# A change to a kernel

A Trainium2 kernel in Tile for eight cores. Each change is traced through the code before it is run; then its result is given, and at the end why.

## The inputs

From the reference program:

~~~python
kernel_name = 'mk_adaln_d1_jaxref_r8_275196'
~~~

The reference program's inputs, by name, type and shape, before any split over the cores:

~~~text
L0_attn_x: bfloat16 [8, 512, 128]
L0_attn_Wq: bfloat16 [128, 128]
L0_attn_bq: bfloat16 [128]
L0_attn_Wk: bfloat16 [128, 128]
L0_attn_bk: bfloat16 [128]
L0_attn_Wv: bfloat16 [128, 128]
L0_attn_bv: bfloat16 [128]
L0_attn_Wo: bfloat16 [128, 128]
L0_attn_bo: bfloat16 [128]
L0_ffn_gate_w: bfloat16 [8, 128]
L0_ffn_gate_b: bfloat16 [8]
L0_ffn_w1: bfloat16 [8, 128, 176]
L0_ffn_b1: bfloat16 [8, 176]
L0_ffn_w3: bfloat16 [8, 128, 176]
L0_ffn_b3: bfloat16 [8, 176]
L0_ffn_w2: bfloat16 [8, 176, 128]
L0_ffn_b2: bfloat16 [8, 128]
L0_ffn_sw1: bfloat16 [128, 176]
L0_ffn_sb1: bfloat16 [176]
L0_ffn_sw3: bfloat16 [128, 176]
L0_ffn_sb3: bfloat16 [176]
L0_ffn_sw2: bfloat16 [176, 128]
L0_ffn_sb2: bfloat16 [128]
L0_c: bfloat16 [8, 128]
L0_wmod: bfloat16 [128, 768]
~~~

## The kernel

This version passes the check below. Parts that the changes do not touch are left out, as marked.

~~~python
import random
import concourse.bass as bass
import concourse.tile as tile
from concourse import mybir
F = mybir.dt.float32
B = mybir.dt.bfloat16
A = mybir.AluOpType
AF = mybir.ActivationFunctionType
X = mybir.AxisListType.X
PSUM = bass.MemoryType.PSUM
BIG = float(2.0 ** 40)
NEG = -1.0e20
EPS = 1e-5
RSQ8 = float(8.0 ** -0.5)
PEN_S = 0.9
TRIES = 150
PECOLS = 1700.0
PHASE = 2.05
TICK = 3.413
RATE = (1200.0, 2350.0, 1930.0)
PEN_Z = 0.4
PEN_F = 0.8
QD = 0.34
QPEN = 0.5
DK = 0.3
PARTS = [(0, 1), (1, 4)]
ORDER = [3, 2, 15, 14, 13, 12, 11, 10, 9, 8, 1, 7, 0, 6, 5, 4]
PB = False
UNITS = [([0, 2, 3], 1, 100.0, 1.0), ([1], 4, 120.0, 1.0)]
def input_shard_spec():
    return {
        "L0_attn_x": (("core_a", "core_b", "hbm"), None, None),
        "L0_c": (("core_a", "core_b", "hbm"), None),
    }
class Hold:
    def __init__(self, kind):
        self.kind, self.slot = kind, None
class Op:
    pass
INF = float("inf")
HOP = {
    "DVE": {"DVE": 0.13, "ACT": 0.13, "PE": 0.15, "Pool": 0.157},
    "ACT": {"DVE": 0.143, "ACT": 0.15, "PE": 0.175, "Pool": 0.17},
    "PE": {"DVE": 0.198, "ACT": 0.2, "PE": 0.0, "Pool": 0.2},
    "Pool": {"DVE": 0.08, "ACT": 0.08, "PE": 0.125, "Pool": 0.1},
}
class Plan:
    def __init__(self, res):
        self.ops = []
        self.res = res
    def hold(self, kind):
        return Hold(kind)
    def arrival(self, t):
        return t
    def op(self, alts, deps, key, acq=None, rel=None, pen=0.0, tail=0.0):
        o = Op()
        o.pen, o.tail = pen, tail
        o.alts, o.deps, o.key, o.acq, o.rel = alts, list(deps), key, acq, rel
        o.idx = len(self.ops)
        self.ops.append(o)
        return o
    def prepare(self):
        for o in self.ops:
            o.users, o.base = [], 0.0
        for o in self.ops:
            pre = []
            for d in o.deps:
                if isinstance(d, Op):
                    pre.append(d)
                else:
                    o.base = max(o.base, d)
            o.deps = pre
            al = {id(d): d for d in pre}
            for a in o.alts:
                for d in a[3]:
                    al[id(d)] = d
            o.need = len(al)
            for d in al.values():
                d.users.append(o)
    def schedule(self, keys, limit=INF):
        free = {k: [0.0] * n for k, n in self.res.items()}
        eng = {"DVE": 0.0, "ACT": 0.0, "PE": 0.0, "Pool": 0.0}
        need = [o.need for o in self.ops]
        end = [None] * len(self.ops)
        on = [None] * len(self.ops)
        slots = {}
        seq = []
        ready = []
        cols, streak = {}, {}
        def enter(o):
            alts = []
            for i, (e, dur, fn, ex) in enumerate(o.alts):
                t = o.base
                for d in o.deps + ex:
                    t = max(t, end[d.idx] + HOP[on[d.idx]][e])
                alts.append((t, e, dur, o.pen if i else 0.0, i))
            ready.append((keys[o.idx], o.idx, o, alts))
        for o in self.ops:
# ... lines 99 to 101 left out
        while ready:
# ... lines 103 to 106 left out
            for r in ready:
                o = r[2]
                t0 = 0.0
                if o.acq is not None:
                    if o.acq.kind in first:
                        continue
                    first.add(o.acq.kind)
                    t0 = min(free[o.acq.kind])
                    if t0 == INF:
                        continue
                best = None
                for t, e, dur, pen, i in r[3]:
                    t = max(t, t0, eng[e])
                    if best is None or t + dur + pen < best[0]:
                        best = (t + dur + pen, t, e, dur, i)
                cands.append((best[1], r, best))
                low = min(low, best[1])
            if not cands or low > limit:
                return INF, None, None
            _, r, (_, ts, e, dur, i) = next(c for c in cands if c[0] <= low + 0.06)
            ready.remove(r)
# ... lines 128 to 174 left out
def kernel(tc, ins, outs):
    nc = tc.nc
    out = outs[0]
    V, S, G, T, D = nc.vector, nc.scalar, nc.gpsimd, nc.tensor, nc.sync
    ET = mybir.EngineType
    with (
        tc.tile_pool(name="const", bufs=1) as cp,
        tc.tile_pool(name="sp", bufs=1, space=PSUM) as sp,
    ):
        ap = cp
        def ct(shape, dt, name):
            return cp.tile(shape, dt, name=name)
        every = [ct([128, 8, 128 * len(u[0])], B, "every%d" % i) for i, u in enumerate(UNITS)]
        mine = [ct([128, len(u[0]), 128], B, "mine%d" % i) for i, u in enumerate(UNITS)]
# ... lines 189 to 191 left out
        ):
            def row(ap_):
                return ap_.rearrange("(a d) -> a d", a=1)
# ... lines 195 to 236 left out
            psum = {
                "S": [sp.tile([128, 512], F, name="sb%d" % i) for i in range(5)],
                "Z": [sp.tile([128, 512], F, name="zb%d" % i) for i in range(3)],
            }
            plan = Plan({k: len(v) for k, v in psum.items()})
            def bank(h):
                return psum[h.kind][h.slot]
            def one(e):
                return lambda dur, fn, deps, key, **kw: plan.op([(e, dur, fn, [])], deps, key, **kw)
            dv, ac, pe, po = one("DVE"), one("ACT"), one("PE"), one("Pool")
            def either(first, second, deps, key, **kw):
                return plan.op([first + ([],), second + ([],)], deps, key, **kw)
            order = ORDER
            pos = {b_: i for i, b_ in enumerate(order)}
            x_ins = [plan.arrival(t) for t in ((2.45, 3.2) if len(PARTS) > 1 else (2.9,))]
            c_in, wq_in, wk_in, wmod_in, b_in, wv_in, wo_in, row_in, gw_in, ffn_in = [plan.arrival(t) for t in (3.2, 3.7, 4.7, 4.3, 5.1, 5.6, 6.0, 6.5, 7.2, 16.0)]
            idf = ct([128, 128], F, "idf")
# ... lines 254 to 264 left out
            rwT = ct([128, 512], B, "rwT")
            rw = ct([128, 4, 9], B, "rw")
            magic = ct([128, 1], F, "magic")
            vext = ct([128, 4, 4, 33], B, "vext")
            def f_idf():
                G.memset(idf[:], 0.0)
                G.affine_select(out=idf[:], in_=idf[:], compare_op=A.not_equal, fill=1.0, base=0, pattern=[[-1, 128]], channel_multiplier=1)
                G.memset(magic[:], -0.5)
                G.memset(onesb[:], 1.0)
            o_idf = po(1.2, f_idf, [], -200)
            o_idb = dv(0.15, lambda: V.tensor_copy(out=idb[:], in_=idf[:]), [o_idf], -199)
            o_maskg = dv(0.21, lambda: V.tensor_reduce(out=maskg[:], in_=idf[:].rearrange("p (h q) -> p h q", h=16), axis=X, op=A.add), [o_idf], -150)
            o_maskg = po(0.1, lambda: G.tensor_copy(out=maskgb[:], in_=maskg[:]), [o_maskg], -150)
            o_bigi = dv(0.14, lambda: V.tensor_scalar(out=bigi[:], in0=idf[:], scalar1=-BIG, scalar2=None, op0=A.mult), [o_idf], -148)
            def f_caus():
                G.memset(caus[:], NEG)
                G.affine_select(out=caus[:], in_=caus[:], compare_op=A.is_gt, fill=0.0, base=0, pattern=[[1, 128]], channel_multiplier=-1)
            o_caus = po(0.5, f_caus, [o_idf], -198)
            o_bqr = dv(0.34, lambda: V.tensor_copy(out=bqr[:], in_=idf[:].rearrange("p (r q) -> p r q", r=4).unsqueeze(2).to_broadcast([128, 4, 4, 32])), [o_idf], -149)
            def f_onesf():
                G.memset(onesf[:], 1.0)
                G.memset(vext[:], 1.0)
            o_onesf = po(0.6, f_onesf, [o_caus], -150)
            cw = [ct([128, 1], F, "cw%d" % k) for k in range(3)]
            scb = ct([128, 2, 128], B, "scb")
            hs = plan.hold("S")
            o = pe(0.1, lambda: T.matmul(bank(hs)[:, 0:1], lhsT=crow[:], rhs=onesb[0:1, 0:1], start=True, stop=True), [c_in, o_idf], -181, acq=hs)
            o = ac(0.1, lambda: S.activation(cw[0][:], bank(hs)[:, 0:1], AF.Exp, scale=-1.0), [o], -180)
            def f_silu():
                V.tensor_scalar(out=cw[0][:], in0=cw[0][:], scalar1=1.0, scalar2=None, op0=A.add)
                V.reciprocal(out=cw[1][:], in_=cw[0][:])
                V.tensor_tensor(out=cw[2][:], in0=cw[1][:], in1=bank(hs)[:, 0:1], op=A.mult)
                V.tensor_copy(out=scb[:, 0, :], in_=cw[2][:].to_broadcast([128, 128]))
                V.tensor_tensor(out=scb[:, 1, :], in0=cw[2][:].to_broadcast([128, 128]), in1=scb[:, 0, :], op=A.subtract)
            o_scb = dv(1.1, f_silu, [o], -192, rel=hs)
            hm_ = plan.hold("S")
            modc = ct([128, 4], F, "modc")
            def f_modc():
                for i, j in enumerate((0, 3, 1, 4)):
                    for k in range(2):
                        T.matmul(bank(hm_)[:, i:i + 1], lhsT=wmod[:, 128 * j:128 * j + 128], rhs=scb[:, k, 0:1], start=(i == 0 and k == 0), stop=True, skip_group_check=True)
            o = pe(0.3, f_modc, [o_scb, wmod_in], -177, acq=hm_)
            def f_modc2():
                V.tensor_copy(out=modc[:, 0:2], in_=bank(hm_)[:, 0:2])
                V.tensor_scalar(out=modc[:, 2:4], in0=bank(hm_)[:, 2:4], scalar1=1.0, scalar2=None, op0=A.add)
            o_modc = dv(0.15, f_modc2, [o], -176, rel=hm_)
            hg = plan.hold("S")
            modbc = ct([128, 2, 128], F, "modbc")
            def f_modb():
                for i, j in enumerate((2, 5)):
                    for k in range(2):
                        T.matmul(bank(hg)[:, 128 * i:128 * i + 128], lhsT=scb[:, k, :], rhs=wmod[:, 128 * j:128 * j + 128], start=(i == 0 and k == 0), stop=True, skip_group_check=True)
            o = pe(0.3, f_modb, [o_scb, wmod_in], -100, acq=hg)
            o = ac(0.27, lambda: S.copy(modbc[:].rearrange("p k d -> p (k d)"), bank(hg)[:, 0:256]), [o], -90, rel=hg)
            late = []
            pg = ct([128, 2, 128], F, "pg")
            ng = ct([128, 2, 128], F, "ng")
            g1 = po(0.4, lambda: G.tensor_scalar(out=pg[:], in0=modbc[:], scalar1=0.0, scalar2=1.0, op0=A.is_ge, op1=A.mult), [o], 2)
            late.append(g1)
            g2 = po(0.4, lambda: G.tensor_scalar(out=ng[:], in0=modbc[:], scalar1=0.0, scalar2=1.0, op0=A.is_lt, op1=A.mult), [o], 2)
            late.append(g2)
            g1 = dv(0.33, lambda: V.scalar_tensor_tensor(out=pg[:], in0=modbc[:], scalar=0.25, in1=pg[:], op0=A.max, op1=A.mult), [g1], 2)
            g2 = dv(0.33, lambda: V.scalar_tensor_tensor(out=ng[:], in0=modbc[:], scalar=-0.25, in1=ng[:], op0=A.min, op1=A.mult), [g2], 2)
            o_gate = po(0.62, lambda: G.tensor_tensor(out=modbc[:], in0=pg[:], in1=ng[:], op=A.add), [g1, g2], 2)
            wT = [ct([128, 128], B, "wT%d" % i) for i in range(4)]
            o_wT = []
            wop = ct([128, 4, 4, 8], B, "wop")
            o_wop = po(0.35, lambda: G.tensor_copy(out=wop[:], in_=wqkvo[3][:].rearrange("o (g h e) -> o h g e", g=4, h=4)), [wo_in], 2)
            late.append(o_wop)
            for i in range(4):
                h = plan.hold("Z")
                def bf(h=h):
                    return bank(h)[:].bitcast(B)
                k = (-170, -169, -140, 3)[i]
                src = wop[:].rearrange("o h g e -> o (h g e)") if i == 3 else wqkvo[i][:]
                o = pe(0.08, lambda src=src, bf=bf: T.transpose(bf()[:, 0:128], src, idb[:]), [o_idb, (wq_in, wk_in, wv_in, o_wop)[i]], k, acq=h)
                if i == 3:
                    o_wT.append(dv(0.2, lambda bf=bf: V.tensor_tensor(out=wT[3][:], in0=bf()[:, 0:128], in1=modbc[:, 0, :], op=A.mult), [o, o_gate], k, rel=h))
                else:
                    o_wT.append(either(("ACT", 0.16, lambda i=i, bf=bf: S.copy(wT[i][:], bf()[:, 0:128])), ("DVE", 0.2, lambda i=i, bf=bf: V.tensor_copy(out=wT[i][:], in_=bf()[:, 0:128])), [o], k, rel=h))
            bcf = ct([128, 2], F, "bcf")
            bqs = ct([128, 1], F, "bqs")
            gwT = ct([128, 8], F, "gwT")
            hb = plan.hold("Z")
            o = pe(0.1, lambda: T.transpose(bank(hb)[:].bitcast(B)[:, 0:2], brow[:], idb[0:2, 0:2]), [o_idb, b_in], -165, acq=hb)
            def f_bcf():
                V.tensor_copy(out=bcf[:], in_=bank(hb)[:].bitcast(B)[:, 0:2])
            o = dv(0.1, f_bcf, [o], -165, rel=hb)
            o_bcf = dv(0.1, lambda: V.tensor_scalar(out=bqs[:], in0=bcf[:, 0:1], scalar1=RSQ8, scalar2=None, op0=A.mult), [o], -164)
            hgw = plan.hold("Z")
            o = pe(0.1, lambda: T.transpose(bank(hgw)[:].bitcast(B)[:, 0:8], gw[:], idb[0:8, 0:8]), [o_idb, gw_in], 5, acq=hgw)
# ... lines 356 to 365 left out
            o_hT, o_q, o_k, part = [], [], [], {}
            for pi, (ta, tb) in enumerate(PARTS):
                nt = tb - ta
                ky = -190 + 2 * pi
                for t in range(ta, tb):
                    part[t] = pi
                def f_stats(ta=ta, tb=tb):
                    for t in range(ta, tb):
                        V.bn_stats(out=st_[t][:], in_=x[:, t, :])
                    for t in range(ta, tb):
                        V.bn_aggr(out=mv[:, t, :], in_=st_[t][:])
                o = dv(0.28 * nt + 0.1, f_stats, [x_ins[pi]], ky)
                def f_rs(ta=ta, tb=tb, nt=nt):
                    G.tensor_scalar(out=rs[:, ta:tb], in0=mv[:, ta:tb, 1], scalar1=EPS, scalar2=1.0, op0=A.add, op1=A.mult)
                    G.tensor_tensor(out=rs[:, ta:tb], in0=rs[:, ta:tb], in1=magic[:].to_broadcast([128, nt]), op=A.pow)
                o_rs = po(0.5 + 0.165 * nt, f_rs, [o, o_caus], ky)
                o_x = []
                ky = -160 + 2 * pi
                for t in range(ta, tb):
                    o_x.append(dv(0.23, lambda t=t: V.tensor_scalar(out=xn[t][:], in0=x[:, t, :], scalar1=mv[:, t, 0:1], scalar2=rs[:, t:t + 1], op0=A.subtract, op1=A.mult), [o_rs], ky))
                h = plan.hold("Z")
                W, c0 = 128 * nt, 128 * ta
                def f_tx(ta=ta, tb=tb, h=h):
                    for t in range(ta, tb):
                        T.transpose(bank(h)[:].bitcast(B)[:, 128 * (t - ta):128 * (t - ta) + 128], xn[t][:], idb[:])
                o = pe(0.075 * nt, f_tx, o_x + [o_idb], ky, acq=h)
                def f_ha(W=W, c0=c0, h=h):
                    S.activation(hT[:, c0:c0 + W], bank(h)[:].bitcast(B)[:, 0:W], AF.Identity, scale=modc[:, 2:3], bias=modc[:, 0:1])
                def f_hv(W=W, c0=c0, h=h):
                    V.tensor_scalar(out=hT[:, c0:c0 + W], in0=bank(h)[:].bitcast(B)[:, 0:W], scalar1=modc[:, 2:3], scalar2=modc[:, 0:1], op0=A.mult, op1=A.add)
                oh = either(("ACT", W / 1200 + 0.24, f_ha), ("DVE", W / 960 + 0.07, f_hv), [o, o_modc], ky + 1, rel=h)
                o_hT.append(oh)
                for i, dst, lst in ((0, q, o_q), (1, kT, o_k)):
                    h = plan.hold("S")
                    o = pe(W / PECOLS, lambda i=i, c0=c0, W=W, h=h: T.matmul(bank(h)[:, 0:W], lhsT=wT[i][:], rhs=hT[:, c0:c0 + W], start=True, stop=True), [oh, o_wT[i]], ky + 2, acq=h)
                    if i == 0:
                        fa = lambda c0=c0, W=W, h=h: S.activation(q[:, c0:c0 + W], bank(h)[:, 0:W], AF.Identity, scale=RSQ8, bias=bqs[:])
                        fv = lambda c0=c0, W=W, h=h: V.tensor_scalar(out=q[:, c0:c0 + W], in0=bank(h)[:, 0:W], scalar1=RSQ8, scalar2=bqs[:], op0=A.mult, op1=A.add)
                    else:
                        fa = lambda c0=c0, W=W, h=h: S.activation(kT[:, c0:c0 + W], bank(h)[:, 0:W], AF.Identity, bias=bcf[:, 1:2])
                        fv = lambda c0=c0, W=W, h=h: V.tensor_scalar(out=kT[:, c0:c0 + W], in0=bank(h)[:, 0:W], scalar1=bcf[:, 1:2], scalar2=None, op0=A.add)
                    lst.append(either(("DVE", W / 960 + 0.12, fv), ("ACT", W / 1200 + 0.147, fa), [o, o_bcf], ky + 3, rel=h))
            o_qbd = {}
            def spread(blk):
                for hf in (0, 1):
                    def f(E_, hf=hf):
                        E_.tensor_tensor(out=qbd[:, blk, 8 * hf:8 * hf + 8, :], in0=q[:, 32 * blk:32 * blk + 32].unsqueeze(1).to_broadcast([128, 8, 32]), in1=maskgb[:, 8 * hf:8 * hf + 8].unsqueeze(2).to_broadcast([128, 8, 32]), op=A.mult)
                    alts = [("DVE", QD, lambda f=f: f(V), []), ("Pool", 0.62, lambda f=f: f(G), [])]
                    if pos[blk]:
                        alts.reverse()
                    o_qbd[blk, hf] = plan.op(alts, [o_maskg, o_q[part[blk // 4]]], (-131 if pos[blk] == 0 else -129 + pos[blk]) if pos[blk] < 5 else 4.0 * pos[blk] - 16.0, pen=QPEN if pos[blk] else 0.3)
            for blk in ORDER:
                spread(blk)
            qk = ct([128, 3], F, "qk")
# ... lines 420 to 423 left out
            o = pe(0.2, lambda: T.matmul(bank(hd)[:, 0:1], lhsT=onesf[:], rhs=qk[:, 2:3], start=True, stop=True), [o, o_onesf], DK, acq=hd)
            o_dlt = dv(0.1, lambda: V.tensor_scalar(out=dlt[:], in0=bank(hd)[:, 0:1], scalar1=float(2.0 ** -23), scalar2=1e-30, op0=A.mult, op1=A.add), [o], DK, rel=hd)
            hv = plan.hold("Z")
            def f_v():
                for t in range(4):
                    T.matmul(bank(hv)[:, 128 * t:128 * t + 128], lhsT=hT[:, 128 * t:128 * t + 128], rhs=wT[2][:], start=(t == 0), stop=True, skip_group_check=True)
                    T.matmul(bank(hv)[:, 128 * t:128 * t + 128], lhsT=onesb[0:1, 0:128], rhs=rows[:, 136:264], start=False, stop=True, skip_group_check=True)
# ... lines 431 to 438 left out
            def f_pad():
                G.memset(rwT[:], 0.0)
                G.memset(rw[:], 1.0)
# ... lines 442 to 445 left out
            def f_bT():
                for i in range(2):
                    for c in range(13):
                        T.matmul(bank(hbt)[:, 13 * i + c:13 * i + c + 1], lhsT=brw[i][0:1, 128 * c:128 * c + 128], rhs=onesb[0:1, 0:1], start=True, stop=True)
# ... lines 450 to 480 left out
            def pv_(dp, dd, fn, deps, key, tt):
                return plan.op([("Pool", dp, lambda: fn(G), []), ("DVE", dd, lambda: fn(V), [])], deps, key, pen=0.0 if tt == 1 else 1.0)
            def vd(n):
                return n / 960.0 + 0.065
            def sd(n):
                return n / 1200.0 + 0.055
            def pd(n):
                return max(n, 64) / PECOLS
            def score_chain(blk, gs):
                n = 32 * (blk + 1)
                r = blk % 4
                rounds = 4 if blk else 1
                ng = len(gs)
                h = plan.hold("S")
                def view():
                    return psum["S"][h.slot][:, 0:ng * n].rearrange("p (g n) -> p g n", g=ng)
                def open_():
                    v = view()
                    for i, g in enumerate(gs):
                        T.matmul(v[:, i, :], lhsT=qbd[:, blk, 4 * g:4 * g + 4, :], rhs=kT[:, 0:n], start=(i == 0), stop=True, skip_group_check=True)
                    for i in range(ng):
                        T.matmul(v[:, i, n - 32:n], lhsT=bqr[:, r, :, :], rhs=caus[:, 32 * r:32 * r + 32], start=False, stop=True, skip_group_check=True)
                key = 4.0 * pos[blk]
                last = plan.op([("PE", pd(n) * ng + pd(32) * ng, open_, [])], o_k[:part[blk // 4] + 1] + [o_qbd[blk, hf] for hf in sorted({g // 2 for g in gs})] + [o_bqr, o_caus], key, acq=h)
                drp = drps[pos[blk] % 3]
                back = zops[order[pos[blk] - 3]] if pos[blk] >= 3 else []
                for rd in range(rounds):
                    k = key + rd
                    mxs = []
                    for i, g in enumerate(gs):
                        def mx(i=i, g=g, rd=rd):
                            V.max(out=mts[blk][rd][:, g, :], in_=view()[:, i, :])
                        mxs.append(plan.op([("DVE", vd(n), mx, [])], [last], k))
                    seen.setdefault(blk, []).append(mxs)
                    if rd == rounds - 1:
                        break
                    def nbf(rd=rd):
                        G.tensor_tensor(out=nbs[blk][rd][:, gs[0]:gs[-1] + 1], in0=dlt[:].to_broadcast([128, ng]), in1=mts[blk][rd][:, gs[0]:gs[-1] + 1, 7], op=A.subtract)
                    nb = plan.op([("Pool", 0.15, nbf, [])], mxs + [o_dlt], k - 0.5)
                    def rrv():
                        return rrs[h.slot][:, 0:ng * n].rearrange("p (g n) -> p g n", g=ng)
                    def da(rd=rd, rrv=rrv):
                        for i, g in enumerate(gs):
                            S.activation(rrv()[:, i, :], view()[:, i, :], AF.Relu, bias=nbs[blk][rd][:, g:g + 1])
                    def dv_(rd=rd, rrv=rrv):
                        V.tensor_tensor(out=rrv(), in0=view(), in1=mts[blk][rd][:, gs[0]:gs[-1] + 1, 7:8].to_broadcast([128, ng, n]), op=A.is_ge)
                    drop = plan.op([("ACT", ng * (sd(n) + 0.093), da, [nb]), ("DVE", vd(ng * n), dv_, mxs)], [], k + 0.1, pen=PEN_S)
                    def rm_():
                        T.matmul(psum["S"][h.slot][:, 0:ng * n], lhsT=bigi[:], rhs=rrs[h.slot][:, 0:ng * n], start=False, stop=True, skip_group_check=True)
                    last = plan.op([("PE", pd(n * ng), rm_, [])], [drop, o_bigi], k)
                k = key + 3.2
                if not blk:
                    def u0():
                        V.tensor_scalar(out=drp[:, :, 0:n], in0=view(), scalar1=0.5 * NEG, scalar2=None, op0=A.is_lt)
                    return [plan.op([("DVE", vd(ng * n), u0, [])], mxs + back, k, rel=h)]
                last = plan.op([("PE", pd(n) * ng + pd(32) * ng, open_, [])], mxs, k)
                def ua():
                    for i, g in enumerate(gs):
                        S.activation(drp[:, g, 0:n], view()[:, i, :], AF.Relu, scale=-1.0, bias=mts[blk][3][:, g, 7:8])
                def uv():
                    V.tensor_tensor(out=drp[:, gs[0]:gs[-1] + 1, 0:n], in0=view(), in1=mts[blk][3][:, gs[0]:gs[-1] + 1, 7:8].to_broadcast([128, ng, n]), op=A.is_lt)
                return [plan.op([("ACT", ng * (sd(n) + 0.093), ua, []), ("DVE", vd(ng * n), uv, [])], [last] + back, k + 0.1, pen=PEN_Z, rel=h)]
            def values(blk, sel_ops):
                tt, r = blk // 4, blk % 4
                key = 4.0 * pos[blk] + 4
                dg = dgs[pos[blk] % 3]
                first = sum(seen[blk][::4 if blk else 1], [])
                back = zops[order[pos[blk] - 3]] if pos[blk] >= 3 else []
                rc = plan.op([("Pool", 1.0, lambda: G.tensor_tensor(out=dg[:], in0=idb[:].unsqueeze(1).to_broadcast([128, 4, 128]), in1=mts[blk][0][:, :, 0:1].to_broadcast([128, 4, 128]), op=A.mult), [])], first + [o_idb] + back, key - 2)
                ho = plan.hold("Z" if pos[blk] < 14 else "S")
                def oview():
                    return bank(ho)[:, 0:132].rearrange("p (g d) -> p g d", g=4)
                exps, pts = [], []
                nk = tt + 1
                keys = [128] * tt + [32 * r + 32]
                drp = drps[pos[blk] % 3]
                for kb in range(nk):
                    hz = plan.hold("Z")
                    pt = cp.tile([128, 512], B, name="pt%d_%d" % (blk, kb))
                    zk = key + 1 + 4.0 * (kb + 1) / nk
                    def zo(kb=kb, hz=hz):
                        z = psum["Z"][hz.slot]
                        K = keys[kb]
                        T.matmul(z[0:K, :], lhsT=kT[:, 128 * kb:128 * kb + K], rhs=qbd[:, blk, :, :], start=True, stop=True)
                        T.matmul(z[0:K, :], lhsT=mones[:, 0:K], rhs=dg[:].rearrange("p g q -> p (g q)"), start=False, stop=True, skip_group_check=True)
                        for g in range(4):
                            T.matmul(z[0:K, 128 * g:128 * g + 128], lhsT=drp[:, g, 128 * kb:128 * kb + K], rhs=bigi[:], start=False, stop=True, skip_group_check=True)
                    o1 = plan.op([("PE", pd(1536), zo, [])], [rc, o_mones] + sel_ops, zk, acq=hz)
                    zops.setdefault(blk, []).append(o1)
                    def ze(hz=hz, pt=pt, K=keys[kb]):
                        S.activation(pt[0:K, :], psum["Z"][hz.slot][0:K, :], AF.Exp)
                    o3 = plan.op([("ACT", sd(512), ze, [])], [o1], zk + 0.1, rel=hz)
                    exps.append(o3)
                    pts.append(pt)
                def avf():
                    for kb in range(nk):
                        for g in range(4):
                            T.matmul(oview()[:, g, :], lhsT=pts[kb][0:keys[kb], 128 * g:128 * g + 128], rhs=vext[0:keys[kb], kb, g, :], start=(kb == 0 and g == 0), stop=(kb == tt and g == 3), skip_group_check=True)
                av = plan.op([("PE", 0.12 * nk, avf, [])], exps + [o_v], key + 5, acq=ho)
                rden = cp.tile([128, 4], F, name="rd%d" % blk)
                xo = cp.tile([128, 4, 4, 8], B, name="xo%d" % blk)
                xos[blk] = xo
                n1 = plan.op([("DVE", 0.1, lambda: V.reciprocal(out=rden[:], in_=oview()[:, :, 32]), [])], [av], key)
                def n3f():
                    V.tensor_tensor(out=xo[:].rearrange("p h g e -> p g h e"), in0=oview()[:, :, 0:32].rearrange("p g (h e) -> p g h e", h=4), in1=rden[:].unsqueeze(2).unsqueeze(3).to_broadcast([128, 4, 4, 8]), op=A.mult)
                xo_ops[blk] = plan.op([("DVE", 0.2, n3f, [])], [n1], key, rel=ho)
            def tail(tt):
                hm = plan.hold("S" if tt == 1 else "Z")
                key = 4.0 * max(pos[4 * tt + r] for r in range(4)) + 6
                sl = slice(128 * tt, 128 * tt + 128)
                def at():
                    return bank(hm)
                def t1():
                    for r in range(4):
                        for h in range(4):
                            p = slice(32 * h, 32 * h + 32)
                            T.matmul(at()[p, 32 * r:32 * r + 32], lhsT=xos[4 * tt + r][p, h, :, :].rearrange("p g e -> p (g e)"), rhs=idb[p, p], start=True, stop=True)
                a = plan.op([("PE", 0.45, t1, [])], [xo_ops[4 * tt + r] for r in range(4)] + [o_idb], key, acq=hm)
                a = either(("ACT", 0.16, lambda: S.copy(attnT[:, sl], at()[:, 0:128])), ("DVE", 0.2, lambda: V.tensor_copy(out=attnT[:, sl], in_=at()[:, 0:128])), [a], key)
                a = plan.op([("PE", 0.1, lambda: T.matmul(at()[:, 256:384], lhsT=attnT[:, sl], rhs=wT[3][:], start=True, stop=True), [])], [a, o_wT[3]], key)
                a = dv(0.2, lambda: V.tensor_tensor(out=x1[:, slot[tt], :], in0=at()[:, 256:384], in1=xb[:, tt, :], op=A.add), [a, o_xb], key, rel=hm)
                return a
            mv2 = ct([128, 4, 2], F, "mv2")
            st2 = [ct([128, 6], F, "su%d" % t) for t in range(4)]
            rs2 = ct([128, 4], F, "rs2")
            h2 = [ct([128, 128], F, "h2_%d" % t) for t in range(4)]
            h2f = [ct([128, 128], F, "h2f%d" % t) for t in range(4)]
            h2b = ct([128, 512], B, "h2b")
            small = [[ct([128, 8], F, "sm%d_%d" % (t, i)) for i in range(4)] for t in range(4)]
            cols = ct([128, 4, 4], F, "cols")
            h_ops, rw_ops = {}, {}
            def route(tt, a):
                key = 4.0 * max(pos[4 * tt + r] for r in range(4)) + 7
                sl = slice(128 * slot[tt], 128 * slot[tt] + 128)
                a = dv(0.2, lambda: V.bn_stats(out=st2[tt][:], in_=x1[:, slot[tt], :]), [a], key)
                a = dv(0.075, lambda: V.bn_aggr(out=mv2[:, tt, :], in_=st2[tt][:]), [a], key)
                def f_rs2():
                    G.tensor_scalar(out=rs2[:, tt:tt + 1], in0=mv2[:, tt, 1:2], scalar1=EPS, scalar2=1.0, op0=A.add, op1=A.mult)
                    G.tensor_tensor(out=rs2[:, tt:tt + 1], in0=rs2[:, tt:tt + 1], in1=magic[:], op=A.pow)
                a = po(0.65, f_rs2, [a], key)
                a = dv(0.26, lambda: V.tensor_scalar(out=h2[tt][:], in0=x1[:, slot[tt], :], scalar1=mv2[:, tt, 0:1], scalar2=rs2[:, tt:tt + 1], op0=A.subtract, op1=A.mult), [a], key)
                hm = plan.hold("S" if tt == 1 else "Z")
                a = pe(0.15, lambda: T.transpose(bank(hm)[:, 0:128], h2[tt][:], idf[:]), [a], key, acq=hm)
                b = ac(0.3, lambda: S.activation(h2f[tt][:], bank(hm)[:, 0:128], AF.Identity, scale=modc[:, 3:4], bias=modc[:, 1:2]), [a, o_modc], key, rel=hm)
                hl = plan.hold("S" if tt == 1 else "Z")
                h_ops[tt] = pv_(0.35, 0.14, lambda E_: E_.tensor_copy(out=h2b[:, sl], in_=h2f[tt][:]), [b], key, tt)
                a = pe(0.25, lambda: T.matmul(bank(hl)[:, 0:8], lhsT=h2f[tt][:], rhs=gwT[:], start=True, stop=True), [b, o_gwT], key, acq=hl)
                e, p, bi, t8 = small[tt]
                c0, c1 = cols[:, tt, 0:1], cols[:, tt, 1:2]
                lg = lambda: bank(hl)[:, 0:8]
                a = dv(0.08, lambda: V.tensor_reduce(out=c0, in_=lg(), axis=X, op=A.max, negate=True), [a], key)
                a = ac(0.25, lambda: S.activation(e[:], lg(), AF.Exp, bias=c0, accum_out=c1), [a], key, rel=hl)
                a = dv(0.08, lambda: V.reciprocal(out=cols[:, tt, 2:3], in_=c1), [a], key)
                o_p = dv(0.07, lambda: V.tensor_scalar(out=p[:], in0=e[:], scalar1=cols[:, tt, 2:3], scalar2=None, op0=A.mult), [a], key)
                o_b = dv(0.07, lambda: V.tensor_tensor(out=bi[:], in0=p[:], in1=gbb[:], op=A.add), [o_p, o_gbb], key)
                a = dv(0.075, lambda: V.max(out=t8[:], in_=bi[:]), [o_b], key)
                a = dv(0.07, lambda: V.scalar_tensor_tensor(out=rw[:, tt, 0:8], in0=bi[:], scalar=t8[:, 1:2], in1=p[:], op0=A.is_ge, op1=A.mult), [a, o_pad], key)
                hr = plan.hold("S" if tt == 1 else "Z")
                a = pe(0.1, lambda: T.transpose(bank(hr)[:].bitcast(B)[0:9, 0:128], rw[:, tt, :], idb[:]), [a], key, acq=hr)
                rw_ops[tt] = either(("ACT", 0.2, lambda: S.copy(rwT[0:9, sl], bank(hr)[:].bitcast(B)[0:9, 0:128])), ("DVE", 0.2, lambda: V.tensor_copy(out=rwT[0:9, sl], in_=bank(hr)[:].bitcast(B)[0:9, 0:128])), [a], key, rel=hr)
            def ffn(tts, groups, nm, key, step, mine, every, sem, tail_):
                t0, nt = slot[tts[0]], len(tts)
                N = 128 * nt
                ts = slice(128 * t0, 128 * t0 + N)
                deps = [h_ops[t] for t in tts]
                rdeps = [rw_ops[t] for t in tts]
                hy = plan.hold("S")
                y = lambda: bank(hy)[:, 0:N].rearrange("p (t d) -> p t d", t=nt)
                prev = None
                W = N * max(len(g) for g in groups)
                bufs = [[ct([128, W], F if n_ == "th" else B, "%s%s%d" % (n_, nm, i)) for n_ in ("u", "pv", "th", "g1", "gq")] for i in range(4)]
                downs = []
                for gi, cs in enumerate(groups):
                    w = N * len(cs)
                    k = key + step * gi
                    u, pv, th, g1, gq = bufs[gi % 4]
                    old = [downs[gi - 4]] if gi >= 4 else []
                    ha, hb_, hr = plan.hold("S"), plan.hold("Z"), plan.hold("S")
                    def up(h, i_, cs=cs):
                        for i, c in enumerate(cs):
                            o_ = bank(h)[:, N * i:N * i + N]
                            T.matmul(o_, lhsT=(w1, w3)[i_][:, 128 * c:128 * c + 128], rhs=h2b[:, ts], start=(i == 0), stop=True, skip_group_check=True)
                            if PB or len(cs) > 1:
                                T.matmul(o_, lhsT=brw[i_][:, 128 * c:128 * c + 128], rhs=onesb[:, 0:N], start=False, stop=True, skip_group_check=True)
                    grp = PB or len(cs) > 1
                    c_ = cs[0]
                    a = pe(pd(w) * (2 if grp else 1), lambda ha=ha, up=up: up(ha, 0), deps + old + [ffn_in] + ([] if grp else [o_bT]), k, acq=ha)
                    b = pe(pd(w) * (2 if grp else 1), lambda hb_=hb_, up=up: up(hb_, 1), deps + [ffn_in] + ([] if grp else [o_bT]), k, acq=hb_)
                    if grp:
                        a = ac(sd(w), lambda u=u, ha=ha, w=w: S.copy(u[:, 0:w], bank(ha)[:, 0:w]), [a], k, rel=ha)
                        a = dv(vd(w), lambda u=u, pv=pv, hb_=hb_, w=w: V.tensor_tensor(out=pv[:, 0:w], in0=bank(hb_)[:, 0:w], in1=u[:, 0:w], op=A.mult), [a, b], k, rel=hb_)
                    else:
                        a = ac(sd(w) + 0.093, lambda u=u, ha=ha, w=w, c_=c_: S.activation(u[:, 0:w], bank(ha)[:, 0:w], AF.Identity, bias=bT[:, c_:c_ + 1]), [a], k, rel=ha)
                        a = dv(vd(w) + 0.06, lambda u=u, pv=pv, hb_=hb_, w=w, c_=c_: V.scalar_tensor_tensor(out=pv[:, 0:w], in0=bank(hb_)[:, 0:w], scalar=bT[:, 13 + c_:14 + c_], in1=u[:, 0:w], op0=A.add, op1=A.mult), [a, b], k, rel=hb_)
                    o_th = ac(sd(w), lambda th=th, pv=pv, w=w: S.activation(th[:, 0:w], pv[:, 0:w], AF.Tanh, scale=0.5), [a], k)
                    src, dep = pv, a
                    if cs[0] < 11:
                        def fr(hr=hr, cs=cs):
                            for i, c in enumerate(cs):
                                T.matmul(bank(hr)[:, N * i:N * i + N], lhsT=esel[:, 128 * c:128 * c + 128], rhs=rwT[:, ts], start=(i == 0), stop=True, skip_group_check=True)
                        r = pe(pd(w), fr, rdeps + [o_esel], k, acq=hr)
                        dep = dv(vd(w), lambda g1=g1, pv=pv, hr=hr, w=w: V.tensor_tensor(out=g1[:, 0:w], in0=bank(hr)[:, 0:w], in1=pv[:, 0:w], op=A.mult), [a, r], k, rel=hr)
                        src = g1
                    def fin_v(th=th, src=src, gq=gq, w=w):
                        V.scalar_tensor_tensor(out=gq[:, 0:w], in0=th[:, 0:w], scalar=1.0, in1=src[:, 0:w], op0=A.add, op1=A.mult)
                    def fin_p1(th=th, w=w):
                        G.tensor_scalar(out=th[:, 0:w], in0=th[:, 0:w], scalar1=1.0, scalar2=1.0, op0=A.add, op1=A.mult)
                    def fin_p2(th=th, src=src, gq=gq, w=w):
                        G.tensor_tensor(out=gq[:, 0:w], in0=th[:, 0:w], in1=src[:, 0:w], op=A.mult)
                    def fin_p(fin_p1=fin_p1, fin_p2=fin_p2):
                        fin_p1()
                        fin_p2()
                    a = plan.op([("Pool", 0.2 + 0.0032 * w, fin_p, []), ("DVE", vd(w), fin_v, [])], [o_th, dep], k, pen=PEN_F)
                    def down(cs=cs, gq=gq, first=(gi == 0)):
                        for i, c in enumerate(cs):
                            for t in range(nt):
                                T.matmul(y()[:, t, :], lhsT=gq[:, N * i + 128 * t:N * i + 128 * t + 128], rhs=w2[:, c, :], start=(first and i == 0 and t == 0), stop=False, skip_group_check=True)
                    prev = pe(pd(w), down, [a] + o_w2s + ([prev] if prev else []), k, acq=hy if gi == 0 else None)
                    downs.append(prev)
                def bias():
                    for t in range(nt):
                        T.matmul(y()[:, t, :], lhsT=rwT[0:9, 128 * (t0 + t):128 * (t0 + t) + 128], rhs=b2r[:], start=False, stop=True, skip_group_check=True)
                k = key + step * len(groups)
                a = pe(0.2, bias, [prev, o_b2g] + rdeps, k)
                a = dv(vd(N), lambda: V.tensor_tensor(out=mine[:], in0=y(), in1=x1[:, t0:t0 + nt, :], op=A.add), [a], k, rel=hy)
                def send():
                    cc.remote_dma_broadcast_einops(every[:], mine[:].rearrange("p t d -> p (t d)"), remote_sem=sem, repeat="R p f -> S p R f")
                    cc.wait_inc(sem, 16, acquire=[every[:]])
                    for t in range(nt):
                        D.dma_start(out=out[:, 128 * tts[t]:128 * tts[t] + 128, :].rearrange("b p d -> p b d"), in_=every[:, :, 128 * t:128 * t + 128])
                po(0.2, send, [a], k, tail=tail_)
            left = {t: 4 for t in range(4)}
            for blk in order:
                n = 32 * (blk + 1)
                per = 1 if n > 256 else 2 if n > 128 else 4
                sel_ops = []
                for g0 in range(0, 4, per):
                    sel_ops += score_chain(blk, list(range(g0, g0 + per)))
                values(blk, sel_ops)
                left[blk // 4] -= 1
                if not left[blk // 4]:
                    route(blk // 4, tail(blk // 4))
            for i, (tts, per, key, step) in enumerate(UNITS):
                groups = [list(range(c, min(c + per, 11))) for c in range(0, 11, per)] + [list(range(c, min(c + per, 13))) for c in range(11, 13, per)]
                ffn(tts, groups, "ABCD"[i], key, step, mine[i], every[i], cc.sems[i], 5.5 if i == len(UNITS) - 1 else 11.5)
            flat = {b_: [o for m_ in seen[b_] for o in m_] for b_ in seen}
            for i, o in enumerate(late):
                o.deps.append(flat[14][i])
            for i, o in enumerate(later):
                o.deps.append(flat[11][3 * i])
            for blk in order[5:]:
                for hf in (0, 1):
                    o_qbd[blk, hf].deps.append(flat[order[max(pos[blk] - 6, 0)]][0])
            plan.emit()
~~~

## The check

Each version is built for the chip and then run in the instruction-level simulator with its race detector on. The run must end, and the outputs must be finite and agree with the reference within bounds. A version can fail by a data race, a semaphore race, a deadlock, NaN or inf, wrong values, a read of memory that it has not written, or a refusal by the build. The simulator fills memory that was never written with NaN and refuses most reads of bytes that still belong to an earlier tile. Tile gives a tile its slot at its first write; tiles of one tag take their slots in the order in which the code first writes them, while other ready work may be reordered; a deadlock over slots is found when the kernel is built. The race detector takes semaphore waits and drains, with what follows from them, as order. Queue order serves between TensorE's matmuls and transposes, except in the row-tile case below; on another engine it does not order a compute instruction's write after an earlier compute instruction's read, whatever the distance. It also counts as data races, when nothing orders them, two engines on one PSUM bank and 32-partition quadrant, reads included; two matmuls from different row tiles of one tiling mode into one bank and quadrant; and two Pool instructions in which different Q7 cores both read or both write the same 16 partitions, the cores being counted from each operand's start partition. A wait on an engine's compute instruction covers its earlier compute instructions. Most reads of SBUF or PSUM bytes last written under another tensor's name are refused, padding included.

## Change 1, to the kernel above

~~~diff
--- before.py
+++ after.py
@@ -24,9 +24,9 @@
 QPEN = 0.5
 DK = 0.3
 PARTS = [(0, 1), (1, 4)]
-ORDER = [3, 2, 15, 14, 13, 12, 11, 10, 9, 8, 1, 7, 0, 6, 5, 4]
+ORDER = [3, 15, 2, 14, 1, 13, 0, 12, 11, 10, 9, 8, 7, 6, 5, 4]
 PB = False
-UNITS = [([0, 2, 3], 1, 100.0, 1.0), ([1], 4, 120.0, 1.0)]
+UNITS = [([0, 2, 3], 1, 100.0, 1.0, 11.5), ([1], 4, 120.0, 1.0, 5.5)]
 def input_shard_spec():
     return {
         "L0_attn_x": (("core_a", "core_b", "hbm"), None, None),
@@ -319,9 +319,9 @@
             late = []
             pg = ct([128, 2, 128], F, "pg")
             ng = ct([128, 2, 128], F, "ng")
-            g1 = po(0.4, lambda: G.tensor_scalar(out=pg[:], in0=modbc[:], scalar1=0.0, scalar2=1.0, op0=A.is_ge, op1=A.mult), [o], 2)
+            g1 = po(1.02, lambda: G.tensor_scalar(out=pg[:], in0=modbc[:], scalar1=0.0, scalar2=1.0, op0=A.is_ge, op1=A.mult), [o], 2)
             late.append(g1)
-            g2 = po(0.4, lambda: G.tensor_scalar(out=ng[:], in0=modbc[:], scalar1=0.0, scalar2=1.0, op0=A.is_lt, op1=A.mult), [o], 2)
+            g2 = po(1.02, lambda: G.tensor_scalar(out=ng[:], in0=modbc[:], scalar1=0.0, scalar2=1.0, op0=A.is_lt, op1=A.mult), [o], 2)
             late.append(g2)
             g1 = dv(0.33, lambda: V.scalar_tensor_tensor(out=pg[:], in0=modbc[:], scalar=0.25, in1=pg[:], op0=A.max, op1=A.mult), [g1], 2)
             g2 = dv(0.33, lambda: V.scalar_tensor_tensor(out=ng[:], in0=modbc[:], scalar=-0.25, in1=ng[:], op0=A.min, op1=A.mult), [g2], 2)
@@ -580,9 +580,9 @@
                 rden = cp.tile([128, 4], F, name="rd%d" % blk)
                 xo = cp.tile([128, 4, 4, 8], B, name="xo%d" % blk)
                 xos[blk] = xo
-                n1 = plan.op([("DVE", 0.1, lambda: V.reciprocal(out=rden[:], in_=oview()[:, :, 32]), [])], [av], key)
+                n1 = plan.op([("ACT", 0.06, lambda: S.copy(rden[:], oview()[:, :, 32]), []), ("DVE", 0.075, lambda: V.tensor_copy(out=rden[:], in_=oview()[:, :, 32]), [])], [av], key, pen=0.1)
                 def n3f():
-                    V.tensor_tensor(out=xo[:].rearrange("p h g e -> p g h e"), in0=oview()[:, :, 0:32].rearrange("p g (h e) -> p g h e", h=4), in1=rden[:].unsqueeze(2).unsqueeze(3).to_broadcast([128, 4, 4, 8]), op=A.mult)
+                    V.tensor_tensor(out=xo[:].rearrange("p h g e -> p g h e"), in0=oview()[:, :, 0:32].rearrange("p g (h e) -> p g h e", h=4), in1=rden[:].unsqueeze(2).unsqueeze(3).to_broadcast([128, 4, 4, 8]), op=A.divide)
                 xo_ops[blk] = plan.op([("DVE", 0.2, n3f, [])], [n1], key, rel=ho)
             def tail(tt):
                 hm = plan.hold("S" if tt == 1 else "Z")
@@ -617,8 +617,10 @@
                 def f_rs2():
                     G.tensor_scalar(out=rs2[:, tt:tt + 1], in0=mv2[:, tt, 1:2], scalar1=EPS, scalar2=1.0, op0=A.add, op1=A.mult)
                     G.tensor_tensor(out=rs2[:, tt:tt + 1], in0=rs2[:, tt:tt + 1], in1=magic[:], op=A.pow)
-                a = po(0.65, f_rs2, [a], key)
-                a = dv(0.26, lambda: V.tensor_scalar(out=h2[tt][:], in0=x1[:, slot[tt], :], scalar1=mv2[:, tt, 0:1], scalar2=rs2[:, tt:tt + 1], op0=A.subtract, op1=A.mult), [a], key)
+                a = po(0.76, f_rs2, [a], key)
+                def f_h2(E_):
+                    E_.tensor_scalar(out=h2[tt][:], in0=x1[:, slot[tt], :], scalar1=mv2[:, tt, 0:1], scalar2=rs2[:, tt:tt + 1], op0=A.subtract, op1=A.mult)
+                a = either(("Pool", 0.6, lambda: f_h2(G)), ("DVE", 0.26, lambda: f_h2(V)), [a], key, pen=-0.3 if tt == 1 else 0.5)
                 hm = plan.hold("S" if tt == 1 else "Z")
                 a = pe(0.15, lambda: T.transpose(bank(hm)[:, 0:128], h2[tt][:], idf[:]), [a], key, acq=hm)
                 b = ac(0.3, lambda: S.activation(h2f[tt][:], bank(hm)[:, 0:128], AF.Identity, scale=modc[:, 3:4], bias=modc[:, 1:2]), [a, o_modc], key, rel=hm)
@@ -630,11 +632,10 @@
                 lg = lambda: bank(hl)[:, 0:8]
                 a = dv(0.08, lambda: V.tensor_reduce(out=c0, in_=lg(), axis=X, op=A.max, negate=True), [a], key)
                 a = ac(0.25, lambda: S.activation(e[:], lg(), AF.Exp, bias=c0, accum_out=c1), [a], key, rel=hl)
-                a = dv(0.08, lambda: V.reciprocal(out=cols[:, tt, 2:3], in_=c1), [a], key)
-                o_p = dv(0.07, lambda: V.tensor_scalar(out=p[:], in0=e[:], scalar1=cols[:, tt, 2:3], scalar2=None, op0=A.mult), [a], key)
-                o_b = dv(0.07, lambda: V.tensor_tensor(out=bi[:], in0=p[:], in1=gbb[:], op=A.add), [o_p, o_gbb], key)
+                o_p = po(0.12, lambda: G.tensor_tensor(out=p[:], in0=e[:], in1=c1.to_broadcast([128, 8]), op=A.divide), [a], key)
+                o_b = po(0.12, lambda: G.tensor_tensor(out=bi[:], in0=p[:], in1=gbb[:], op=A.add), [o_p, o_gbb], key)
                 a = dv(0.075, lambda: V.max(out=t8[:], in_=bi[:]), [o_b], key)
-                a = dv(0.07, lambda: V.scalar_tensor_tensor(out=rw[:, tt, 0:8], in0=bi[:], scalar=t8[:, 1:2], in1=p[:], op0=A.is_ge, op1=A.mult), [a, o_pad], key)
+                a = dv(0.13, lambda: V.scalar_tensor_tensor(out=rw[:, tt, 0:8], in0=bi[:], scalar=t8[:, 1:2], in1=p[:], op0=A.is_ge, op1=A.mult), [a, o_pad], key)
                 hr = plan.hold("S" if tt == 1 else "Z")
                 a = pe(0.1, lambda: T.transpose(bank(hr)[:].bitcast(B)[0:9, 0:128], rw[:, tt, :], idb[:]), [a], key, acq=hr)
                 rw_ops[tt] = either(("ACT", 0.2, lambda: S.copy(rwT[0:9, sl], bank(hr)[:].bitcast(B)[0:9, 0:128])), ("DVE", 0.2, lambda: V.tensor_copy(out=rwT[0:9, sl], in_=bank(hr)[:].bitcast(B)[0:9, 0:128])), [a], key, rel=hr)
@@ -720,9 +721,9 @@
                 left[blk // 4] -= 1
                 if not left[blk // 4]:
                     route(blk // 4, tail(blk // 4))
-            for i, (tts, per, key, step) in enumerate(UNITS):
+            for i, (tts, per, key, step, tail_) in enumerate(UNITS):
                 groups = [list(range(c, min(c + per, 11))) for c in range(0, 11, per)] + [list(range(c, min(c + per, 13))) for c in range(11, 13, per)]
-                ffn(tts, groups, "ABCD"[i], key, step, mine[i], every[i], cc.sems[i], 5.5 if i == len(UNITS) - 1 else 11.5)
+                ffn(tts, groups, "ABCD"[i], key, step, mine[i], every[i], cc.sems[i], tail_)
             flat = {b_: [o for m_ in seen[b_] for o in m_] for b_ in seen}
             for i, o in enumerate(late):
                 o.deps.append(flat[14][i])
~~~

### Trace

**1. Inventory, in diff order.**
- `ORDER` is permuted. It feeds `pos`, the keys, the `drps`/`dgs` index `pos % 3`, `back`, the kind of `ho`, and the added dependencies.
- `UNITS` entries gain a fifth item, the tail estimate.
- `g1`/`g2`: duration 0.4 becomes 1.02.
- `n1`: a copy of the denominator PSUM column (ACT or DVE) replaces the reciprocal. `n3f` divides by `rden`.
- `route`: `f_rs2` gets a new estimate. `h2` may run on Pool or DVE.
- `route`: the reciprocal into `cols[:, tt, 2:3]` goes. `p` and `bi` move to Pool, with a divide. The `rw` estimate is raised.
- The loop over `UNITS` unpacks five items and passes `tail_`.

**2. Is `ORDER` a permutation?** 3, 15, 2, 14, 1, 13, 0, 12, 11, 10, 9, 8, 7, 6, 5, 4 holds each of 0..15 once. `left` reaches zero for tile 0 at blk 0 (pos 6), tile 3 at blk 12 (pos 7), tile 2 at blk 8 (pos 11) and tile 1 at blk 4 (pos 15). `route(blk // 4, tail(blk // 4))` therefore runs once per tile before `ffn` reads `h_ops`. All keys exist.

**3. Rotating buffers.** `drp = drps[pos[blk] % 3]`, and `back = zops[order[pos[blk] - 3]]`. At pos 0..2 `back` is empty. At pos 3 (blk 14) the buffer is that of pos 0 (blk 3), and `back` is blk 3's `zo` matmuls. At pos 6 (blk 0) it waits for blk 14, and at pos 15 (blk 4) for blk 7 at pos 12. The lists are filled when `values` runs, in the same order, so none is missing.

Could a short block leave columns that a long one reads unwritten? `zo` reads `128*kb` to `128*kb + keys[kb]`, and the keys sum to `128*tt + 32*r + 32 = n`. The writer covers `0:n` for each g. Blk 15 reads 512 and writes 512; blk 0 reads 32, and `u0` writes 32 for all four g. No stale column is read.

**4. Added dependencies.** In the printed lines `late` has g1, g2 and `o_wop`, indexed `flat[14][0..2]`. Blk 14 has n = 480, one g per chain, 4 chains of 4 rounds, so 16 entries. `flat[11][3 * i]` also indexes 16 entries; the length of `later` is in left-out lines, but blk 11's list keeps its length under any order. For `order[5:]`, pos 5 and 6 wait on blk 3, pos 7 on blk 15, and pos 12 on blk 0, whose list has 4 entries. Each points to an earlier position, so the edges form no cycle through score chains.

**5. Can a held bank cause a plan deadlock?** `tail(0)` now runs at pos 6, holding a Z bank from `t1` until `x1` is formed, and needs `o_wT[3]`. That hangs on `late`, hence on maxima of blk 14's first chain at pos 3. Blk 0's selection itself has `back` equal to blk 14's `zops`, so those maxima are finished before `t1` can acquire. `wT[3]` then needs a Z bank, with key 3.

Suppose `o_xb` waited on blk 11 (its lines are left out). Tails 0 and 3 would then hold two Z banks. One Z bank remains: each `zo` acquires it and `ze` releases it, then `av` acquires it and `n3f` releases it. Blk 11 can proceed, since its score chain uses S. `wT[3]` also needs only one, briefly. S holds for score chains wait on `zops` three positions back, which need only earlier chains. No closed loop is found in printed lines. A trial that does get stuck returns `INF, None, None`; the choice among trials is left out.

**6. Early and late inputs.** Blk 15 is at pos 1. Its dependencies are `o_k[:part[3] + 1]`, both parts, and `o_qbd[15, hf]`, which depends on `o_q[1]`. The matmul cannot precede K for keys 0..511. Blk 3 at pos 0 needs part 0 only, with n = 128, as before.

**7. `UNITS`.** The printed uses are `len(u[0])` and the five-way unpacking. The first carries 11.5, the second 5.5, matching the old expression. `tail_` does not shadow the function `tail`. Lines 189-191 and 254-264 are unseen.

**8. `n1` and `n3f`.** `oview()[:, :, 32]` is `[128, 4]`, `rden` is `[128, 4]` F. ACT and DVE may both read PSUM, which the Trainium skill allows for any dtype aligned to its element; the offset 33·g + 32 is counted in fp32.

Could ACT's read collide with DVE's read of the same bank in `n3f`? `n3f` reads `rden`, which `n1` writes, so Tile's read-after-write wait puts it after the copy completes. It also follows `av` through `n1`. The release stays on `n3f`, the last reader.

`n3f` has one PSUM tensor input and one SBUF, within the rule of at most one PSUM input per VectorE instruction. `o / den` equals `o * (1/den)` up to rounding. The denominator is the `vext` ones column: `f_onesf` sets 1.0, and a sum of exponentials is positive. Is `divide` an ALU operation there? The Trainium skill describes `DIVIDE` in the Vector ALU used by reciprocal; it does not say whether `tensor_tensor` accepts it. This remains a small open risk.

**9. `h2` on Pool.** `either(...)` passes `pen` on; `first + ([],)` makes four-tuples. The negative `pen` only shifts choice. Operands `x1`, `mv2`, `rs2`, `h2` are all SBUF from `ct` or slices that Pool may read (`x1` is written by DVE as an SBUF sum). All start at partition 0 and span 128, so each Q7 core stays on its own 16. `rs2` is written by Pool just before: Tile tracks it. Subtract then multiply matches the DVE form.

**10. Softmax on Pool.** `e` and `c1 = cols[:, tt, 1:2]` are written by ACT's `activation(..., accum_out=c1)`. The Pool divide reads both after that, via `[a]`. No GpSimd operand lies in PSUM: `lg()` is read only by DVE and ACT, and `rel=hl` stays on the ACT op. `c1.to_broadcast([128, 8])` has the form of `magic[:].to_broadcast([128, nt])`. `bi` reads `p` and `gbb` under the dependency `o_gbb`.

Does anything still read `cols[:, tt, 2:3]`? Its only printed reader was the removed multiply. Then `V.max` reads `bi` and the final DVE op reads `bi`, `t8`, `p`; Tile puts Pool-to-DVE waits there. The threshold is compared with the same stored `bi`, so top-2 selection is self-consistent. Exact division also stays close to a softmax reference.

**11. Space.** No tile is added and no shape grows; `pool.tile` names stay unique per block.

**12. Weighing.** No race, missing write or cycle follows from the printed lines. The riskiest new access is the ACT read of the `ho` bank beside DVE's division; it is closed by `[n1]` and the `rden` data dependency. Remaining doubt lies in `A.divide` being accepted on both engines and in left-out users of `ORDER` or `UNITS`. A pass is forecast.

Verdict before the run: it passes the check (chance of passing: 84 in 100).

### Result

The version was refused by the build.

~~~text
AssertionError: tensor_tensor on nc.gpsimd: divide with in0 dt.float32, in1 dt.float32 and out dt.float32 has no Pool-engine datapath: with a floating-point out the Pool engine runs only pow, or add, subtract and mult on floating-point inputs (neuron-cc: NCC_IBIR766 "the Pool engine only supports pow/add/subtract/mult for float TensorTensor", or NCC_IXCG966 / NCC_IXCG083 when in0 is a 32- or 64-bit integer); use nc.vector.tensor_tensor
~~~

## Trying a fix

The build refuses a tensor_tensor on nc.gpsimd whose op is divide with in0, in1 and out all float32; with a floating-point output the Pool engine runs only pow, or add, subtract and mult on floating-point inputs. The printed line is o_p in route, which the change moved to Pool: G.tensor_tensor(out=p[:], in0=e[:], in1=c1.to_broadcast([128, 8]), op=A.divide). Its e, cols and p are F tiles, so all three dtypes match. Step 10 checked its memory and order, not its operation, and step 12 left the doubt open. A repair has to form e / c1 on an engine with a divide for floats. The message names nc.vector.tensor_tensor, so that one operation moves to DVE and keeps the direct division. The following add into bi is allowed on Pool and stays. n3f also divides, but on nc.vector; the Pool choice of h2 uses subtract and mult in a tensor_scalar. Neither is the form refused.

~~~diff
--- before.py
+++ after.py
@@ -633,5 +633,5 @@
                 a = dv(0.08, lambda: V.tensor_reduce(out=c0, in_=lg(), axis=X, op=A.max, negate=True), [a], key)
                 a = ac(0.25, lambda: S.activation(e[:], lg(), AF.Exp, bias=c0, accum_out=c1), [a], key, rel=hl)
-                o_p = po(0.12, lambda: G.tensor_tensor(out=p[:], in0=e[:], in1=c1.to_broadcast([128, 8]), op=A.divide), [a], key)
+                o_p = dv(0.07, lambda: V.tensor_tensor(out=p[:], in0=e[:], in1=c1.to_broadcast([128, 8]), op=A.divide), [a], key)
                 o_b = po(0.12, lambda: G.tensor_tensor(out=bi[:], in0=p[:], in1=gbb[:], op=A.add), [o_p, o_gbb], key)
                 a = dv(0.075, lambda: V.max(out=t8[:], in_=bi[:]), [o_b], key)
~~~

The only printed Pool division is gone, and the message itself points to the vector form. Both inputs of the DVE division are SBUF tiles starting at partition 0, and Tile orders ACT to DVE to Pool to DVE through e, p and bi. The remaining risk is what the first refusal hid: h2 on Pool with two per-partition scalars, the DVE division in n3f with a PSUM input, and the new block order against left-out lines. A pass is likelier than not. Chance of passing: 80 in 100.

The patched version stopped with an error in the simulator.

~~~text
concourse.bass_interp.WorkerFailure: Worker process crashed during simulation: 1 (exit code 1), 2 (exit code 1), 3 (exit code 1), 4 (exit code 1), 5 (exit code 1), 6 (exit code 1), 7 (exit code 1), 8 (exit code 1)
Worker 1 raised NotImplementedError: DVE TensorTensor wait:S[Activation_88]>=41 out=[dt.bfloat16@xo3_385_set:[[128, 128], [8, 4], [32, 4], [1, 8]]] in=[dt.float32@zb1_163_set:[[512, 128], [33, 4], [1, 32]], dt.float32@rd3_384_set:[[4, 128], [1, 4], [0, 4], [0, 8]]] op=AluOpType.divide  update:S[DVE_88]++1 layer=timed_kernel: divide has no VectorE implementation on trn2 (neuron-cc rejects it); use GpSimd
(The other workers' errors are in this exception's `raised`, and on stderr.)
~~~

### A second try, on top of the first

The Pool refusal is gone, but the first try's cause was wrong in taking VectorE for an engine with a divide: its patch put o_p there, and a fault that the build refusal hid now shows. Worker 1 stops at a DVE TensorTensor with op divide, in float32 zb1 and rd3, out bfloat16 xo3. That is n3f of blk 3, first in ORDER: in0 is the PSUM view [33, 4], [1, 32], in1 is rden with steps of 0. The change set A.divide there, and made n1 a plain copy. The message's advice, GpSimd, cannot serve: in0 lies in PSUM, and the first message refuses a float divide on Pool. Hence no printed tensor_tensor may divide. n1 has to store the reciprocal and n3f multiply; o_p needs the same, with the reciprocal on DVE in the free column cols[:, tt, 2:3] and the product on Pool, as the change intended.

~~~diff
--- before.py
+++ after.py
@@ -581,7 +581,7 @@
                 xo = cp.tile([128, 4, 4, 8], B, name="xo%d" % blk)
                 xos[blk] = xo
-                n1 = plan.op([("ACT", 0.06, lambda: S.copy(rden[:], oview()[:, :, 32]), []), ("DVE", 0.075, lambda: V.tensor_copy(out=rden[:], in_=oview()[:, :, 32]), [])], [av], key, pen=0.1)
+                n1 = plan.op([("DVE", 0.1, lambda: V.reciprocal(out=rden[:], in_=oview()[:, :, 32]), [])], [av], key)
                 def n3f():
-                    V.tensor_tensor(out=xo[:].rearrange("p h g e -> p g h e"), in0=oview()[:, :, 0:32].rearrange("p g (h e) -> p g h e", h=4), in1=rden[:].unsqueeze(2).unsqueeze(3).to_broadcast([128, 4, 4, 8]), op=A.divide)
+                    V.tensor_tensor(out=xo[:].rearrange("p h g e -> p g h e"), in0=oview()[:, :, 0:32].rearrange("p g (h e) -> p g h e", h=4), in1=rden[:].unsqueeze(2).unsqueeze(3).to_broadcast([128, 4, 4, 8]), op=A.mult)
                 xo_ops[blk] = plan.op([("DVE", 0.2, n3f, [])], [n1], key, rel=ho)
             def tail(tt):
@@ -633,5 +633,6 @@
                 a = dv(0.08, lambda: V.tensor_reduce(out=c0, in_=lg(), axis=X, op=A.max, negate=True), [a], key)
                 a = ac(0.25, lambda: S.activation(e[:], lg(), AF.Exp, bias=c0, accum_out=c1), [a], key, rel=hl)
-                o_p = dv(0.07, lambda: V.tensor_tensor(out=p[:], in0=e[:], in1=c1.to_broadcast([128, 8]), op=A.divide), [a], key)
+                a = dv(0.08, lambda: V.reciprocal(out=cols[:, tt, 2:3], in_=c1), [a], key)
+                o_p = po(0.12, lambda: G.tensor_tensor(out=p[:], in0=e[:], in1=cols[:, tt, 2:3].to_broadcast([128, 8]), op=A.mult), [a], key)
                 o_b = po(0.12, lambda: G.tensor_tensor(out=bi[:], in0=p[:], in1=gbb[:], op=A.add), [o_p, o_gbb], key)
                 a = dv(0.075, lambda: V.max(out=t8[:], in_=bi[:]), [o_b], key)
~~~

No divide is left in the printed code. Both reciprocals and the n3f product are forms that passed before the change, and a float32 mult on Pool is allowed by the first message. Tile orders the DVE reciprocal before the Pool product through cols. No tile is added. What stays open is the h2 alternative on Pool, the new order of blocks against left-out lines, and values close to the top-2 threshold, none of which a run has yet reached to the end. Chance of passing: 86 in 100.

The patched version passed the check.

The run confirms that reciprocals on DVE, with products on DVE and Pool, pass the check; nothing was run on a chip. The patch cures the fault, but gives up direct division and the ACT choice for `n1`: the `n1` and `n3f` lines are again those from before the change. No hunk was tested alone. The second try's "n1 has to store the reciprocal" is too strong: a copy followed by a separate reciprocal would also supply it. The first try's "A repair has to form e / c1 on an engine with a divide for floats" is false too: a reciprocal and a product need no such engine.

## Why change 1 failed

Two rules decide the case, and each comes from a message. The build gives Pool's floating-point `tensor_tensor` only pow, add, subtract and mult, so the `G` line in `route` cannot be built. The simulator then states that VectorE has no divide for `tensor_tensor` on trn2, so `n3f` cannot run either. The build did not stop at that line once the Pool divide was gone.

Before the change both places used `V.reciprocal` and then a multiply, which needs neither form.

On a chip. The build refuses this version, so no program exists and nothing reaches a chip.

The trace in hindsight. Step 10 went wrong. It took the Pool divide as sound after testing memory, ordering and the broadcast form, and never asked whether the operation is legal for float32 on that engine. Step 8 raised the divide question for the DVE `n3f` and called it a small open risk; the second run shows that it was a real fault. Step 12 named the doubt about divide on both engines, but left it unresolved and forecast a pass, which was false.

The printed code gave a hint: each printed floating-point Pool `tensor_tensor` in the earlier kernel uses `A.add`, `A.subtract`, `A.mult` or `A.pow`, and no printed line on either engine used `A.divide`. The Trainium skill describes the iterative divide of VectorE's ALU as what its reciprocal runs on. That supports `V.reciprocal`, and does not show that `tensor_tensor` may divide.

The first message's pointer to `nc.vector.tensor_tensor` was not proof either, as the run of the first try showed. The patched version divides nowhere in the printed lines.

Step 8 also says that `n3f` waits for the copy to complete because it reads `rden`; that ordering argument stands, and holds for the reciprocal too.

To carry over. When a change puts a divide into elementwise arithmetic, check the ALU operation on that engine as well as memory and order: on trn2 a float `tensor_tensor` may divide on neither Pool nor VectorE, so take the reciprocal with `V.reciprocal` and multiply. A refusal that names another engine does not show that the operation exists there.
